# A change to a kernel

A Trainium2 kernel in Tile. Each change is traced through the code before it is run; then its result is given, and at the end why.

## The inputs

The reference program's inputs, by name, type and shape:

~~~text
x: float32 [3125, 256]
src: int32 [53125]
dst: int32 [53125]
edge_weight: float32 [53125]
L0_gnn_W0: float32 [128, 256]
L0_gnn_b0: float32 [128]
L0_gnn_W1: float32 [128, 128]
L0_gnn_b1: float32 [128]
L0_mix_wq: float32 [256, 256]
L0_mix_wk: float32 [256, 256]
L0_mix_wv: float32 [256, 256]
L0_mix_wo: float32 [256, 256]
L0_mix_bo: float32 [256]
L0_mix_ln_k_g: float32 [64]
L0_mix_ln_k_b: float32 [64]
L0_mix_ln_v_g: float32 [64]
L0_mix_ln_v_b: float32 [64]
L0_ffn_gate_w: float32 [256, 8]
L0_ffn_gate_b: float32 [8]
L0_ffn_w1: float32 [8, 256, 1024]
L0_ffn_b1: float32 [8, 1024]
L0_ffn_w2: float32 [8, 1024, 256]
L0_ffn_b2: float32 [8, 256]
~~~

## The kernel

This version passes the check below.

~~~python
from contextlib import ExitStack
import concourse.bass as bass
import concourse.tile as tile
from concourse import mybir
from concourse.masks import make_identity
from concourse._compat import with_exitstack
FP = mybir.dt.float32
BF = mybir.dt.bfloat16
I32 = mybir.dt.int32
AF = mybir.ActivationFunctionType
ALU = mybir.AluOpType
AX = mybir.AxisListType
PSUM = bass.MemoryType.PSUM
P = 128
N = 3125
D = 256
HD = 128
NE = 53125
NT = 25
NP = NT * P
LAST = N - (NT - 1) * P
SW = 512
STRIPS = [(0, 4), (4, 4), (8, 4), (12, 4), (16, 4), (20, 3), (23, 2)]
EL = 125
EK = NE // EL
EW = 5
NWIN = EK // EW
DUMP = NP * NP
GR = 5
NG = N // GR
GC = 125
NC = NG // GC
SLOT = 128
CA = NP // P
GP = GR * CA
GB = 16
NEXP = 8
CAP = 489
CT = [(j * P, min(P, CAP - j * P)) for j in range((CAP + P - 1) // P)]
F = 1024
FC = F // P
XROWS = NEXP * CAP
FAR = 1 << 20
XW = 2 * D + 2
EPS = 1e-5
FMAX = 3.4028234663852886e38
def rows_all(ap, offset, n):
    return bass.AP(tensor=ap.tensor, offset=ap.offset + offset, ap=[[0, P], [1, n]])
@with_exitstack
def gps_layer(ctx: ExitStack, tc: tile.TileContext, a: dict, out: bass.AP):
    nc = tc.nc
    both = nc.dram_tensor("adj", [2, NP * NP + EW * P, 1], FP, kind="Internal").ap()
    adj = both[0]
    keys = nc.dram_tensor("keys", [NE], FP, kind="Internal").ap()
    xbuf = nc.dram_tensor("xbuf", [XROWS, XW], FP, kind="Internal").ap()
    adj_rows = adj[0 : NP * NP].rearrange("(c r) one -> c (r one)", r=NP)
    const = ctx.enter_context(tc.tile_pool(name="const", bufs=1))
    keep = ctx.enter_context(tc.tile_pool(name="keep", bufs=1))
    small = ctx.enter_context(tc.tile_pool(name="small", bufs=3))
    ps_acc = ctx.enter_context(tc.tile_pool(name="ps_acc", bufs=2, space=PSUM))
    ps_mm = ctx.enter_context(tc.tile_pool(name="ps_mm", bufs=2, space=PSUM))
    def acc(side):
        return ps_acc.tile([P, SW], FP, tag=f"acc{side % 2}", name=f"acc{side % 2}")
    mm_pools = [ps_mm]
    def mm():
        mm_pools.append(mm_pools.pop(0))
        return mm_pools[-1].tile([P, SW], FP, tag="mm", name="mm")
    ident = const.tile([P, P], FP)
    make_identity(nc, ident)
    eps_t = const.tile([P, 1], FP)
    nc.vector.memset(eps_t, EPS)
    xa = keep.tile([P, NT, D], FP, tag="xa", name="xa")
    xn = keep.tile([P, NT, D], FP, tag="xn", name="xn")
    def load_tiles(dst, src, t0, t1):
        full = min(t1, NT - 1)
        if full > t0:
            nc.scalar.dma_start(
                dst[:, t0:full, :], src[t0 * P : full * P, :].rearrange("(t p) d -> p t d", p=P)
            )
        if t1 == NT:
            nc.scalar.dma_start(dst[:LAST, NT - 1, :], src[(NT - 1) * P : N, :])
    def inv_sqrt(dst, var, nt):
        v = small.tile([P, 4], FP, tag="nv", name="nv")[:, :nt]
        h = small.tile([P, 4], I32, tag="nh", name="nh")[:, :nt]
        t = small.tile([P, 4], FP, tag="nt", name="nt")[:, :nt]
        nc.vector.tensor_scalar(v, var, EPS, None, op0=ALU.add)
        nc.vector.tensor_scalar(h, v.bitcast(I32), 1, None, op0=ALU.arith_shift_right)
        nc.vector.tensor_scalar(
            dst.bitcast(I32), h, -1.0, float(0x5F3759DF), op0=ALU.mult, op1=ALU.add
        )
        for _ in range(3):
            nc.vector.scalar_tensor_tensor(t, dst, -0.5, dst, op0=ALU.mult, op1=ALU.mult)
            nc.vector.tensor_tensor(t, t, v, ALU.mult)
            nc.vector.scalar_tensor_tensor(dst, t, 1.5, dst, op0=ALU.add, op1=ALU.mult)
    def layer_norm(dst, src, nt):
        mv = small.tile([P, 4, 2], FP, tag="mv", name="mv")
        for j in range(nt):
            st = small.tile([P, 6], FP, tag="st", name="st")
            nc.vector.bn_stats(st, src[:, j, :])
            nc.vector.bn_aggr(mv[:, j, :], st)
        rs = small.tile([P, 4], FP, tag="rs", name="rs")
        nc.scalar.activation(rs[:, :nt], mv[:, :nt, 1], AF.Sqrt, bias=eps_t, scale=1.0)
        nc.vector.reciprocal(rs[:, :nt], rs[:, :nt])
        for j in range(nt):
            nc.vector.tensor_scalar(
                dst[:, j, :], src[:, j, :], mv[:, j, 0:1], rs[:, j : j + 1],
                op0=ALU.subtract, op1=ALU.mult,
            )
    def transposed(dst, src, nt):
        for d in range(2):
            pt = mm()
            for j in range(nt):
                nc.tensor.transpose(
                    pt[:, j * P : (j + 1) * P], src[:, j, d * P : (d + 1) * P], ident
                )
            nc.scalar.copy(dst[:, d, : nt * P], pt[:, : nt * P])
    def softmax(dst, src, nt, w):
        mx = small.tile([P, 4], FP, tag="mx", name="mx")
        nc.vector.tensor_reduce(mx[:, :nt], src, AX.X, ALU.max)
        nc.vector.tensor_tensor(
            dst, src, mx[:, :nt, None].to_broadcast([P, nt, w]), ALU.subtract
        )
        nc.scalar.activation(dst, dst, AF.Exp)
        sm = small.tile([P, 4], FP, tag="sm", name="sm")
        nc.vector.tensor_reduce(sm[:, :nt], dst, AX.X, ALU.add)
        nc.vector.reciprocal(sm[:, :nt], sm[:, :nt])
        nc.vector.tensor_tensor(
            dst, dst, sm[:, :nt, None].to_broadcast([P, nt, w]), ALU.mult
        )
    def general():
        with ExitStack() as ph:
            build = ph.enter_context(tc.tile_pool(name="g_build", bufs=1))
            wide = ph.enter_context(tc.tile_pool(name="g_wide", bufs=4))
            junk = ph.enter_context(tc.tile_pool(name="g_junk", bufs=2))
            win = ph.enter_context(tc.tile_pool(name="g_win", bufs=4))
            zero = build.tile([P, NP], FP)
            nc.vector.memset(zero, 0.0)
            def key_of(dst, t_src, t_dst):
                ri = build.tile([EL, EK], I32, tag="ri", name="ri")
                ci = build.tile([EL, EK], I32, tag="ci", name="ci")
                nc.sync.dma_start(ri, t_src)
                nc.sync.dma_start(ci, t_dst)
                rf = build.tile([EL, EK], FP, tag="rf", name="rf")
                cf = build.tile([EL, EK], FP, tag="cf", name="cf")
                nc.vector.tensor_copy(rf, ri)
                nc.vector.tensor_copy(cf, ci)
                nc.vector.scalar_tensor_tensor(
                    dst, cf, float(NP), rf, op0=ALU.mult, op1=ALU.add
                )
            key_f = build.tile([EL, EK], FP)
            key_of(key_f, a["src"], a["dst"])
            nc.sync.dma_start(keys.rearrange("(p k) -> p k", k=EK), key_f)
            key_c = build.tile([EL, EK], FP)
            key_of(key_c, a["src_c"], a["dst_c"])
            di = build.tile([EL, EK], I32)
            nc.gpsimd.iota(
                di.rearrange("p (w j) -> p w j", j=EW), pattern=[[0, NWIN], [EL, EW]],
                base=DUMP, channel_multiplier=1,
            )
            to_dump = build.tile([EL, EK], FP)
            nc.vector.tensor_copy(to_dump, di)
            nc.vector.tensor_sub(to_dump, to_dump, key_c)
            ei = build.tile([EL, EW * EL], I32)
            nc.gpsimd.iota(ei, pattern=[[1, EW * EL]], base=0, channel_multiplier=-1)
            later = build.tile([EL, EW * EL], BF)
            nc.vector.tensor_scalar(later, ei, 0.0, None, op0=ALU.is_gt)
            sums = build.tile([EL, EK], FP)
            idx = build.tile([EL, EK], I32)
            for t in range(NT):
                nc.gpsimd.dma_start(adj_rows[t * P : (t + 1) * P, :], zero)
            nc.gpsimd.dma_start(
                adj[NP * NP :].rearrange("(p f) one -> p (f one)", p=P), zero[:, :EW]
            )
            def window(w):
                kb = wide.tile([P, EW * EL], FP, tag="kb", name="kb")
                vb = wide.tile([P, EW * EL], FP, tag="vb", name="vb")
                nc.sync.dma_start(kb, rows_all(keys, w * EW * EL, EW * EL))
                nc.sync.dma_start(vb, rows_all(a["edge_weight"], w * EW * EL, EW * EL))
                seen = win.tile([EL, EW], FP, tag="seen", name="seen")
                for j in range(EW):
                    k = w * EW + j
                    key = key_c[:, k : k + 1]
                    n = (j + 1) * EL
                    jk = junk.tile([EL, EW * EL], FP, tag="jk", name="jk")
                    nc.vector.scalar_tensor_tensor(
                        jk[:, :n], kb[:EL, :n], key, vb[:EL, :n], op0=ALU.is_equal, op1=ALU.mult,
                        accum_out=sums[:, k : k + 1],
                    )
                    n = (EW - j) * EL
                    jb = junk.tile([EL, EW * EL], BF, tag="jb", name="jb")
                    nc.vector.scalar_tensor_tensor(
                        jb[:, :n], kb[:EL, j * EL :], key, later[:, :n], op0=ALU.is_equal,
                        op1=ALU.mult, accum_out=seen[:, j : j + 1],
                    )
                cols = slice(w * EW, (w + 1) * EW)
                nc.vector.scalar_tensor_tensor(
                    seen, seen, 0.0, to_dump[:, cols], op0=ALU.is_gt, op1=ALU.mult
                )
                nc.vector.tensor_add(idx[:, cols], seen, key_c[:, cols])
                for k in range(w * EW, (w + 1) * EW):
                    sc = nc.gpsimd.indirect_dma_start(
                        out=adj,
                        out_offset=bass.IndirectOffsetOnAxis(ap=idx[:, k : k + 1], axis=0),
                        in_=sums[:, k : k + 1],
                        in_offset=None,
                        compute_op=ALU.add,
                    )
                    if k > w * EW:
                        tc.declare_no_dep(
                            sc.ins, group=f"window{w}", reason="cells of a window are distinct"
                        )
                    tc.add_to_no_dep_group(f"window{w}", sc.ins)
            for w in range(NWIN):
                window(w)
    att_scope = ctx.enter_context(ExitStack())
    xt_pool = att_scope.enter_context(tc.tile_pool(name="xt_pool", bufs=1, side="right"))
    xnT = xt_pool.tile([P, 2, NP], FP)
    CH = 5
    def load_part(pool, s, q):
        t0, nt = STRIPS[s]
        c0, w = t0 * P, min(nt * P, N - t0 * P)
        at = pool.tile([P, CH, SW], FP, tag="at", name="at")
        r0, full = q * CH * P, min(CH, (N - q * CH * P) // P)
        nc.sync.dma_start(
            at[:, :full, :w],
            adj_rows[r0 : r0 + full * P, c0 : c0 + w].rearrange("(c p) r -> p c r", p=P),
        )
        if full < CH:
            nc.sync.dma_start(at[:LAST, full, :w], adj_rows[r0 + full * P : N, c0 : c0 + w])
        return at
    def multiply(ps, stationary, s, c, a_rows):
        t0, nt = STRIPS[s]
        w = min(nt * P, N - t0 * P)
        k = P if c < NT - 1 else LAST
        for d in range(len(ps)):
            nc.tensor.matmul(
                ps[d][:, :w], stationary(c, d)[:k], a_rows[:k, :w],
                start=(c == 0), stop=(c == NT - 1),
            )
    def xn_block(c, d):
        return xn[:, c, d * P : (d + 1) * P]
    with ExitStack() as ph:
        build = ph.enter_context(tc.tile_pool(name="build", bufs=1))
        early = ExitStack()
        find = early.enter_context(tc.tile_pool(name="find", bufs=1))
        prep = early.enter_context(tc.tile_pool(name="prep", bufs=NC))
        tab_i = find.tile([EL, EK + 1], I32)
        tab = find.tile([EL, EK + 2], FP)
        nc.sync.dma_start(tab_i[:, :EK], a["dst"])
        nc.sync.dma_start(tab_i[: EL - 1, EK : EK + 1], a["dst"][1:, 0:1])
        nc.vector.memset(tab[:, EK : EK + 1], 1e9)
        nc.vector.memset(xa[:, NT - 1, :], 0.0)
        load_tiles(xa, a["x"], 0, 4)
        load_tiles(xa, a["x"], 4, NT)
        fi = find.tile([P, 1], I32)
        nc.gpsimd.iota(fi, pattern=[[0, 1]], base=0, channel_multiplier=EK)
        ti = find.tile([P, NG], I32)
        nc.gpsimd.iota(ti, pattern=[[GR, NG]], base=0, channel_multiplier=0)
        gi = find.tile([P, NC], I32)
        nc.gpsimd.iota(gi, pattern=[[GR * GC, NC]], base=0, channel_multiplier=GR)
        si = find.tile([P, P], I32)
        nc.gpsimd.iota(si, pattern=[[1, P]], base=0, channel_multiplier=0)
        thr = find.tile([P, NG], FP)
        nc.vector.tensor_copy(thr, ti)
        g_thr = build.tile([P, NC], FP)
        nc.vector.tensor_copy(g_thr, gi)
        steps_f = build.tile([P, P], FP)
        nc.vector.tensor_copy(steps_f, si)
        ones_f = find.tile([P, EK], FP)
        nc.vector.memset(ones_f, 1.0)
        nc.vector.tensor_copy(tab[:, :EK], tab_i[:, :EK])
        nc.vector.tensor_copy(tab[: EL - 1, EK : EK + 1], tab_i[: EL - 1, EK : EK + 1])
        nc.vector.tensor_copy(tab[:, EK + 1 :], fi[:EL])
        part = find.tile([EL, NG], FP)
        nc.vector.tensor_scalar(part, thr[:EL], tab[:, EK : EK + 1], None, op0=ALU.is_le)
        nc.vector.scalar_tensor_tensor(
            part, thr[:EL], tab[:, 0:1], part, op0=ALU.is_gt, op1=ALU.mult
        )
        start = find.tile([GC, NC], FP)
        lt = find.tile([GC, EK], FP)
        first = find.tile([GC, NC], FP)
        for c in range(NC):
            p = mm()
            nc.tensor.matmul(
                p[:GC, : EK + 2], part[:, c * GC : (c + 1) * GC], tab, start=True, stop=True
            )
            nc.vector.scalar_tensor_tensor(
                lt, p[:GC, :EK], g_thr[:GC, c : c + 1], ones_f[:GC], op0=ALU.is_lt,
                op1=ALU.mult, accum_out=start[:, c : c + 1],
            )
            nc.vector.tensor_copy(first[:, c : c + 1], p[:GC, EK + 1 : EK + 2])
        some = find.tile([GC, NC], FP)
        nc.vector.tensor_scalar(some, g_thr[:GC], 0.0, None, op0=ALU.is_gt)
        nc.vector.tensor_tensor(start, start, some, ALU.mult)
        nc.vector.tensor_add(start, start, first)
        nc.vector.tensor_scalar(
            start, start, float(NE - SLOT), 0.0, op0=ALU.min, op1=ALU.max
        )
        start_i = find.tile([GC, NC], I32)
        nc.vector.tensor_copy(start_i, start)
        sources, targets = (
            a[x].rearrange("p (k one) -> (p k) one", one=1) for x in ("src", "dst")
        )
        weights = a["edge_weight"].rearrange("(e one) -> e one", one=1)
        edge = build.tile([P, 4, NG], FP)
        matched = find.tile([GC, NC], FP)
        runs = []
        for c in range(NC):
            q = prep.tile([GC, 4, SLOT], FP, tag="q", name="q")
            ends = prep.tile([GC, 2, SLOT], I32, tag="ends", name="ends")
            for dst, of in (
                (ends[:, 0, :], sources), (ends[:, 1, :], targets), (q[:, 3, :], weights)
            ):
                nc.gpsimd.indirect_dma_start(
                    out=dst,
                    out_offset=None,
                    in_=of,
                    in_offset=bass.IndirectOffsetOnAxis(ap=start_i[:, c : c + 1], axis=0),
                )
            runs.append((q, ends))
        for s in range(len(STRIPS)):
            t0, nt = STRIPS[s]
            c0, w = t0 * P, nt * P
            layer_norm(xn[:, t0 : t0 + nt, :], xa[:, t0 : t0 + nt, :], nt)
            transposed(xnT[:, :, c0 : c0 + w], xn[:, t0 : t0 + nt, :], nt)
        for c, (q, ends) in enumerate(runs):
            cut = prep.tile([GC, 2, SLOT], I32, tag="cut", name="cut")
            nc.vector.tensor_scalar(
                cut[:, 0, :], ends[:, 0, :], 7, None, op0=ALU.arith_shift_right
            )
            nc.vector.tensor_scalar(
                cut[:, 1, :], ends[:, 0, :], 127, None, op0=ALU.bitwise_and
            )
            nc.vector.tensor_tensor(
                q[:, 0, :], ends[:, 1, :], g_thr[:GC, c : c + 1].to_broadcast([GC, SLOT]),
                ALU.subtract,
            )
            nc.vector.tensor_copy(q[:, 1:3, :], cut)
            hit = prep.tile([GC, SLOT], FP, tag="hit", name="hit")
            nc.vector.tensor_scalar(hit, q[:, 0, :], float(GR) - 0.5, None, op0=ALU.is_lt)
            nc.vector.scalar_tensor_tensor(
                hit, q[:, 0, :], -0.5, hit, op0=ALU.is_gt, op1=ALU.mult,
                accum_out=matched[:, c : c + 1],
            )
            pt = mm()
            for i in range(4):
                nc.tensor.transpose(
                    pt[:, i * GC : (i + 1) * GC], q[:, i, :], ident[:GC, :GC]
                )
            nc.scalar.copy(
                edge[:, :, c * GC : (c + 1) * GC],
                pt[:, : 4 * GC].rearrange("p (i g) -> p i g", g=GC),
            )
        total = mm()
        nc.tensor.matmul(total[:1, :NC], ones_f[:GC, 0:1], matched, start=True, stop=True)
        found = find.tile([1, 1], FP)
        nc.vector.tensor_reduce(found, total[:1, :NC], AX.X, ALU.add)
        found_i = keep.tile([1, 1], I32, tag="found", name="found")
        nc.vector.tensor_copy(found_i, found)
        early.close()
        side_i = keep.tile([1, 1], I32, tag="side", name="side")
        nc.vector.tensor_scalar(side_i, found, float(NE), None, op0=ALU.is_lt)
        found_v = nc.values_load(found_i[0:1, 0:1], min_val=0, max_val=NE)
        with tc.If(found_v < NE):
            general()
        side = nc.sync.value_load(side_i[0:1, 0:1], min_val=0, max_val=1)
        ps_b = ph.enter_context(tc.tile_pool(name="ps_b", bufs=2, space=PSUM))
        sel = ph.enter_context(tc.tile_pool(name="sel", bufs=3))
        stage = ph.enter_context(tc.tile_pool(name="stage", bufs=2))
        first_a = ph.enter_context(tc.tile_pool(name="first_a", bufs=2))
        ps_0 = [acc(0) for _ in range(2)]
        def batch(g0):
            ng = min(GB, NG - g0)
            row, blk, cell, val = (edge[:, i, g0 : g0 + ng, None] for i in range(4))
            in_row = sel.tile([P, GB, GR], FP, tag="in_row", name="in_row")[:, :ng]
            nc.vector.tensor_tensor(
                in_row, steps_f[:, None, :GR].to_broadcast([P, ng, GR]),
                row.to_broadcast([P, ng, GR]), ALU.is_equal,
            )
            nc.vector.tensor_tensor(in_row, in_row, val.to_broadcast([P, ng, GR]), ALU.mult)
            in_blk = sel.tile([P, GB, CA], FP, tag="in_blk", name="in_blk")[:, :ng]
            nc.vector.tensor_tensor(
                in_blk, steps_f[:, None, :CA].to_broadcast([P, ng, CA]),
                blk.to_broadcast([P, ng, CA]), ALU.is_equal,
            )
            lhs = sel.tile([P, GB, GR, CA], FP, tag="lhs", name="lhs")[:, :ng]
            nc.vector.tensor_tensor(
                lhs, in_row[:, :, :, None].to_broadcast([P, ng, GR, CA]),
                in_blk[:, :, None, :].to_broadcast([P, ng, GR, CA]), ALU.mult,
            )
            rhs = sel.tile([P, GB, P], FP, tag="rhs", name="rhs")[:, :ng]
            nc.vector.tensor_tensor(
                rhs, steps_f[:, None, :].to_broadcast([P, ng, P]),
                cell.to_broadcast([P, ng, P]), ALU.is_equal,
            )
            st = stage.tile([P, GB, P], FP, tag="st", name="st_rows")
            for j0 in range(0, ng, 4):
                nj = min(4, ng - j0)
                p = ps_b.tile([P, SW], FP, tag="b", name="b") if j0 % 8 else acc(1)
                for j in range(nj):
                    nc.tensor.matmul(
                        p[:GP, j * P : (j + 1) * P], lhs[:, j0 + j], rhs[:, j0 + j],
                        start=True, stop=True,
                    )
                nc.scalar.copy(
                    st[:GP, j0 : j0 + nj, :],
                    p[:GP, : nj * P].rearrange("p (g b) -> p g b", b=P),
                )
            rows = both[bass.ds(side, 1), g0 * GP * P : (g0 + ng) * GP * P, :].rearrange(
                "two (g p b) one -> p g (two b one)", p=GP, b=P
            )
            nc.sync.dma_start(rows[:112], st[:112, :ng, :])
            nc.sync.dma_start(rows[112:GP], st[112:GP, :ng, :])
        ready = []
        done = 0
        per = CH * P // GR // GB
        for w in range(0, NG, GB):
            batch(w)
            b = w // GB
            if b % per == 1 and b > per:
                q = b // per - 1
                at = load_part(first_a, 0, q)
                ready += [(q * CH + i, at[:, i, :]) for i in range(CH)]
            if ready and b % 2:
                c, rows = ready.pop(0)
                multiply(ps_0, xn_block, 0, c, rows)
        at = load_part(first_a, 0, NT // CH - 1)
        ready += [(NT - CH + i, at[:, i, :]) for i in range(CH)]
        for c, rows in ready:
            multiply(ps_0, xn_block, 0, c, rows)
    w0T = const.tile([P, 2, HD], FP)
    nc.sync.dma_start(w0T, a["w0T"].rearrange("(c p) n -> p c n", p=P))
    w1T = const.tile([P, HD], FP)
    nc.sync.dma_start(w1T, a["w1T"])
    b0 = const.tile([P, 1], FP)
    nc.sync.dma_start(b0, a["b0"].rearrange("(p one) -> p one", one=1))
    b1 = const.tile([P, HD], FP)
    nc.sync.dma_start(b1, rows_all(a["b1"], 0, HD))
    gate_w = const.tile([P, 2, NEXP], FP)
    nc.sync.dma_start(gate_w, a["gate_w"].rearrange("(c p) n -> p c n", p=P))
    gate_b = const.tile([P, NEXP], FP)
    nc.sync.dma_start(gate_b, rows_all(a["gate_b"], 0, NEXP))
    f_b1 = const.tile([P, NEXP, FC], FP)
    nc.sync.dma_start(f_b1, a["f_b1"].rearrange("p (e f) -> p e f", f=FC))
    ones = const.tile([P, P], FP)
    nc.vector.memset(ones, 1.0)
    gate_c = const.tile([P, 2, NEXP], FP)
    pm = mm()
    for d in range(2):
        nc.tensor.matmul(pm[:, :NEXP], ones, gate_w[:, d, :], start=(d == 0), stop=(d == 1))
    nc.vector.scalar_tensor_tensor(
        gate_c, pm[:, None, :NEXP].to_broadcast([P, 2, NEXP]), -1.0 / D, gate_w,
        op0=ALU.mult, op1=ALU.add,
    )
    ri = const.tile([P, P], I32)
    nc.gpsimd.iota(ri, pattern=[[1, P]], base=0, channel_multiplier=-1)
    upto = const.tile([P, P], FP)
    nc.vector.tensor_scalar(upto, ri, 0.0, None, op0=ALU.is_ge)
    pi = const.tile([P, NEXP], I32)
    nc.gpsimd.iota(pi, pattern=[[-1, NEXP]], base=NEXP, channel_multiplier=0)
    rev = const.tile([P, NEXP], FP)
    nc.vector.tensor_copy(rev, pi)
    qi = const.tile([1, NEXP], I32)
    nc.gpsimd.iota(qi, pattern=[[CAP, NEXP]], base=-1, channel_multiplier=0)
    run = const.tile([P, NEXP], FP)
    nc.vector.memset(run, 0.0)
    nc.vector.tensor_copy(run[:1, :], qi)
    tok = const.tile([P, NT], I32)
    nc.gpsimd.iota(tok, pattern=[[P, NT]], base=0, channel_multiplier=1)
    s_idx = const.tile([P, NT], I32)
    gnn = ctx.enter_context(ExitStack())
    hold = gnn.enter_context(tc.tile_pool(name="hold", bufs=1))
    apool = gnn.enter_context(tc.tile_pool(name="apool", bufs=4))
    zpool = gnn.enter_context(tc.tile_pool(name="zpool", bufs=2))
    g_pool = att_scope.enter_context(tc.tile_pool(name="g_pool", bufs=1, side="right"))
    g = g_pool.tile([P, NT, HD], FP)
    att = att_scope.enter_context(tc.tile_pool(name="att", bufs=1, side="right"))
    w_kv = att.tile([P, 2, 2 * D], FP)
    w_q = att.tile([P, 2, D], FP)
    w_o = att.tile([P, 2, D], FP)
    ln_g = att.tile([P, 8, 64], FP)
    ln_b = att.tile([P, 8, 64], FP)
    b_o = att.tile([P, D], FP)
    kvT = att.tile([P, 2, P], FP)
    kvo = att.tile([P, 2, D], FP)
    w_mix = att.tile([P, 2, D], FP)
    nc.scalar.dma_start(w_kv, a["wkv"].rearrange("(c p) n -> p c n", p=P))
    nc.scalar.dma_start(w_q, a["wq"].rearrange("(c p) n -> p c n", p=P))
    nc.scalar.dma_start(w_o, a["woT"].rearrange("(c p) n -> p c n", p=P))
    nc.scalar.dma_start(b_o, rows_all(a["bo"], 0, D))
    for i, (gain, bias) in enumerate((("ln_k_g", "ln_k_b"), ("ln_v_g", "ln_v_b"))):
        for dst, name in ((ln_g, gain), (ln_b, bias)):
            v = a[name]
            nc.scalar.dma_start(
                dst[:, 4 * i : 4 * i + 4, :],
                bass.AP(tensor=v.tensor, offset=v.offset, ap=[[0, P], [0, 4], [1, 64]]),
            )
    nc.vector.memset(kvT, 0.0)
    kvp = att_scope.enter_context(tc.tile_pool(name="kvp", bufs=2, side="right"))
    hT = hold.tile([P, 2, NP], FP)
    nc.vector.memset(hT[:, :, N:], 0.0)
    empty = hold.tile([P, XW], FP)
    nc.vector.memset(empty, 0.0)
    nc.vector.memset(empty[:, 2 * D + 1 : 2 * D + 2].bitcast(I32), NP)
    n = NEXP * CAP // P
    nc.gpsimd.dma_start(
        xbuf[: n * P, :].rearrange("(p t) d -> p t d", p=P),
        empty[:, None, :].to_broadcast([P, n, XW]),
    )
    nc.gpsimd.dma_start(xbuf[n * P :, :], empty[: NEXP * CAP - n * P, :])
    def spmm(s, stationary, n, between=lambda i: None):
        ps = [acc(s) for _ in range(n)]
        for q in range(NT // CH):
            at = load_part(apool, s, q)
            for i in range(CH):
                multiply(ps, stationary, s, q * CH + i, at[:, i, :])
            between(s * (NT // CH) + q)
        return ps
    ps_kv = att_scope.enter_context(tc.tile_pool(name="ps_kv", bufs=1, space=PSUM))
    pk = [ps_kv.tile([P, P], FP, tag=f"kv{hp}", name=f"pk{hp}") for hp in range(2)]
    def kv_tile(t):
        pkv = mm()
        for d in range(2):
            nc.tensor.matmul(
                pkv, xnT[:, d, t * P : (t + 1) * P], w_kv[:, d, :],
                start=(d == 0), stop=(d == 1),
            )
        p3 = pkv.rearrange("p (h d) -> p h d", d=64)
        mean = small.tile([P, 8], FP, tag="kmean", name="kmean")
        nc.vector.tensor_reduce(mean, p3, AX.X, ALU.add)
        nc.vector.tensor_scalar_mul(mean, mean, 1.0 / 64.0)
        kv = kvp.tile([P, 8, 64], FP, tag="kv", name="kv")
        nc.vector.tensor_tensor(
            kv, p3, mean[:, :, None].to_broadcast([P, 8, 64]), ALU.subtract
        )
        sq = kvp.tile([P, 8, 64], FP, tag="sq", name="sq")
        nc.scalar.activation(sq, kv, AF.Square, scale=0.125)
        rs = small.tile([P, 8], FP, tag="krs", name="krs")
        nc.vector.tensor_reduce(rs, sq, AX.X, ALU.add)
        nc.scalar.activation(rs, rs, AF.Sqrt, bias=eps_t, scale=1.0)
        nc.vector.reciprocal(rs, rs)
        nc.vector.tensor_tensor(kv, kv, rs[:, :, None].to_broadcast([P, 8, 64]), ALU.mult)
        nc.vector.tensor_tensor(kv, kv, ln_g, ALU.mult)
        nc.vector.tensor_tensor(kv, kv, ln_b, ALU.add)
        n = P if t < NT - 1 else LAST
        for hp in range(2):
            nc.tensor.matmul(
                pk[hp], kv[:n, 4 + 2 * hp : 6 + 2 * hp, :], kv[:n, 2 * hp : 2 * hp + 2, :],
                start=(t == 0), stop=(t == NT - 1),
            )
    def mix_weights():
        for hp in range(2):
            for s in range(2):
                r = slice(64 * s, 64 * s + 64)
                nc.vector.tensor_scalar_mul(kvT[r, hp, r], pk[hp][r, r], 1.0 / N)
        for hp in range(2):
            p = mm()
            nc.tensor.matmul(p[:, :D], kvT[:, hp, :], w_o[:, hp, :], start=True, stop=True)
            nc.vector.tensor_copy(kvo[:, hp, :], p[:, :D])
        for i in range(2):
            p = mm()
            for hp in range(2):
                nc.tensor.matmul(
                    p[:, :D], w_q[:, hp, i * P : (i + 1) * P], kvo[:, hp, :],
                    start=(hp == 0), stop=(hp == 1),
                )
            nc.vector.tensor_copy(w_mix[:, i, :], p[:, :D])
    def mix_tiles(t0, nt):
        p = mm()
        for j in range(nt):
            for d in range(2):
                nc.tensor.matmul(
                    p[:, j * D : (j + 1) * D],
                    xnT[:, d, (t0 + j) * P : (t0 + j + 1) * P], w_mix[:, d, :],
                    start=(d == 0), stop=(d == 1),
                )
        x = xa[:, t0 : t0 + nt, :]
        nc.vector.tensor_tensor(
            x, x, p[:, : nt * D].rearrange("p (t d) -> p t d", d=D), ALU.add
        )
        nc.vector.tensor_tensor(x, x, b_o[:, None, :].to_broadcast([P, nt, D]), ALU.add)
    steps = []
    for t in range(NT):
        steps.append(lambda t=t: kv_tile(t))
    steps += [mix_weights] + [None] * 2
    steps += [lambda t=t: mix_tiles(t, min(2, NT - t)) for t in range(0, NT, 2)]
    def beside(i):
        if i < len(steps) and steps[i]:
            steps[i]()
    for s, (t0, nt) in enumerate(STRIPS):
        c0, w = t0 * P, min(nt * P, N - t0 * P)
        ps = spmm(s, xn_block, 2, lambda i: beside(i - NT // CH)) if s else ps_0
        nc.vector.tensor_copy(hT[:, 0, c0 : c0 + w], ps[0][:, :w])
        nc.scalar.copy(hT[:, 1, c0 : c0 + w], ps[1][:, :w])
        pg = mm()
        for j in range(nt):
            for d in range(2):
                nc.tensor.matmul(
                    pg[:, j * HD : (j + 1) * HD],
                    hT[:, d, c0 + j * P : c0 + (j + 1) * P], w0T[:, d, :],
                    start=(d == 0), stop=(d == 1),
                )
        nc.vector.tensor_copy(
            g[:, t0 : t0 + nt, :], pg[:, : nt * HD].rearrange("p (t d) -> p t d", d=HD)
        )
    late = keep.tile([P, NT, D], FP, tag="xn", name="late")
    s0, h_hi = late[:, :, :HD], late[:, :, HD:]
    def padded(p, t0, nt, func, **how):
        w = min(nt * P, N - t0 * P)
        zT = zpool.tile([P, SW], FP, tag="zT", name="zT")
        if w < nt * P:
            nc.vector.memset(zT[:, w : nt * P], 0.0)
        nc.scalar.activation(zT[:, :w], p[:, :w], func, **how)
        return zT
    for s, (t0, nt) in enumerate(STRIPS):
        (p,) = spmm(s, lambda c, d: g[:, c, :], 1, lambda i: beside(i + (len(STRIPS) - 1) * NT // CH))
        zT = padded(p, t0, nt, AF.Identity, bias=b0, scale=1.0)
        pz = mm()
        for j in range(nt):
            nc.tensor.transpose(
                pz[:, j * P : (j + 1) * P], zT[:, j * P : (j + 1) * P], ident
            )
        softmax(
            s0[:, t0 : t0 + nt, :], pz[:, : nt * P].rearrange("p (t d) -> p t d", d=HD), nt, HD
        )
        lo = zpool.tile([P, 4, HD], FP, tag="lo", name="lo")
        for j in range(0, nt, 2):
            m = min(2, nt - j)
            t = t0 + j
            pt = mm()
            for i in range(m):
                for d in range(2):
                    nc.tensor.transpose(
                        pt[:, i * D + d * P : i * D + (d + 1) * P],
                        hT[:, d, (t + i) * P : (t + i + 1) * P], ident,
                    )
            h3 = pt[:, : m * D].rearrange("p (t d) -> p t d", d=D)
            nc.scalar.copy(h_hi[:, t : t + m, :], h3[:, :, HD:])
            nc.vector.tensor_tensor(
                lo[:, j : j + m, :], h3[:, :, :HD], s0[:, t : t + m, :], ALU.add
            )
        nc.scalar.activation(lo[:, :nt, :], lo[:, :nt, :], AF.Tanh)
        x = xa[:, t0 : t0 + nt, :HD]
        nc.vector.tensor_tensor(x, x, lo[:, :nt, :], ALU.add)
    att_scope.close()
    mm_pools.append(ctx.enter_context(tc.tile_pool(name="ps_m2", bufs=2, space=PSUM)))
    wts = ctx.enter_context(tc.tile_pool(name="wts", bufs=2, side="right"))
    def expert_weights(e):
        w1 = wts.tile([P, 2, F], FP, tag="w1", name="w1")
        nc.scalar.dma_start(w1, a["f_w1"][e].rearrange("(c p) f -> p c f", p=P))
        w2 = wts.tile([P, FC, D], FP, tag="w2", name="w2")
        nc.scalar.dma_start(w2, a["f_w2"][e].rearrange("(c p) d -> p c d", p=P))
        b2 = wts.tile([P, D], FP, tag="b2", name="b2")
        nc.scalar.dma_start(b2, rows_all(a["f_b2"], e * D, D))
        return w1, w2, b2
    ahead = [expert_weights(e) for e in range(2)]
    strip = gnn.enter_context(tc.tile_pool(name="strip", bufs=2))
    rpool = gnn.enter_context(tc.tile_pool(name="rpool", bufs=3))
    for s, (t0, nt) in enumerate(STRIPS):
        tiles = slice(t0, t0 + nt)
        def st(tag):
            return small.tile([P, 4, NEXP], FP, tag=tag, name=tag)[:, :nt, :]
        def st1(tag):
            return small.tile([P, 4], FP, tag=tag, name=tag)[:, :nt]
        def wide_(v):
            return v[:, :, None].to_broadcast([P, nt, NEXP])
        rows = rpool.tile([P, 4, XW], FP, tag="rows", name="rows")[:, :nt, :]
        x = rows[:, :, D : 2 * D]
        nc.scalar.copy(x[:, :, :HD], xa[:, tiles, :HD])
        nc.gpsimd.tensor_copy(rows[:, :, 2 * D + 1].bitcast(I32), tok[:, tiles])
        stats = small.tile([P, 4, 2, 6], FP, tag="stats", name="stats")
        for j in range(nt):
            nc.vector.bn_stats(stats[:, j, 0, :], x[:, j, :HD])
        (p,) = spmm(s, lambda c, d: s0[:, c, :], 1)
        zT = padded(p, t0, nt, AF.Copy)
        pz = mm()
        for j in range(nt):
            nc.tensor.matmul(
                pz[:, j * HD : (j + 1) * HD], zT[:, j * P : (j + 1) * P], w1T,
                start=True, stop=True,
            )
        s1 = strip.tile([P, 4, HD], FP, tag="s1", name="s1")[:, :nt, :]
        nc.vector.tensor_tensor(
            s1, pz[:, : nt * HD].rearrange("p (t d) -> p t d", d=HD),
            b1[:, None, :].to_broadcast([P, nt, HD]), ALU.add,
        )
        mx = st1("mx1")
        nc.vector.tensor_reduce(mx, s1, AX.X, ALU.max, negate=True)
        sm = st1("sm1")
        for j in range(nt):
            nc.scalar.activation(
                s1[:, j, :], s1[:, j, :], AF.Exp, bias=mx[:, j : j + 1], scale=1.0,
                accum_out=sm[:, j : j + 1],
            )
        nc.vector.reciprocal(sm, sm)
        for j in range(nt):
            nc.vector.scalar_tensor_tensor(
                s1[:, j, :], s1[:, j, :], sm[:, j : j + 1], h_hi[:, t0 + j, :],
                op0=ALU.mult, op1=ALU.add,
            )
        nc.scalar.activation(s1, s1, AF.Tanh)
        nc.vector.tensor_tensor(x[:, :, HD:], xa[:, tiles, HD:], s1, ALU.add)
        xT = strip.tile([P, 2, SW], FP, tag="xT", name="xT")
        transposed(xT, x, nt)
        pg = mm()
        for j in range(nt):
            for d in range(2):
                nc.tensor.matmul(
                    pg[:, j * NEXP : (j + 1) * NEXP], xT[:, d, j * P : (j + 1) * P],
                    gate_c[:, d, :], start=(d == 0), stop=(d == 1),
                )
        mv = small.tile([P, 4, 2], FP, tag="mv", name="mv")[:, :nt, :]
        for j in range(nt):
            nc.vector.bn_stats(stats[:, j, 1, :], x[:, j, HD:])
            nc.vector.bn_aggr(mv[:, j, :], stats[:, j, :, :])
        rs = st1("rs2")
        inv_sqrt(rs, mv[:, :, 1], nt)
        logit = st("logit")
        nc.vector.tensor_tensor(
            logit, pg[:, : nt * NEXP].rearrange("p (t e) -> p t e", e=NEXP), wide_(rs), ALU.mult
        )
        nc.vector.tensor_tensor(
            logit, logit, gate_b[:, None, :].to_broadcast([P, nt, NEXP]), ALU.add
        )
        top = st1("top")
        nc.vector.tensor_reduce(top, logit, AX.X, ALU.max)
        oh = st("oh")
        nc.vector.tensor_tensor(oh, logit, wide_(top), ALU.is_ge)
        nc.vector.tensor_tensor(oh, oh, rev[:, None, :].to_broadcast([P, nt, NEXP]), ALU.mult)
        first = st1("first")
        nc.vector.tensor_reduce(first, oh, AX.X, ALU.max)
        nc.vector.tensor_tensor(oh, oh, wide_(first), ALU.is_equal)
        pp = mm()[:, : nt * NEXP]
        p3 = pp.rearrange("p (t e) -> p t e", e=NEXP)
        nc.tensor.matmul(
            pp, ones, run[:, None, :].to_broadcast([P, nt, NEXP]), start=True, stop=False
        )
        for j in range(nt - 1):
            nc.tensor.matmul(
                p3[:, j + 1 :, :], ones,
                oh[:, j : j + 1, :].to_broadcast([P, nt - 1 - j, NEXP]), start=False, stop=False,
            )
        nc.tensor.matmul(pp, upto, oh, start=False, stop=True)
        nmr = st1("nmr")
        nc.vector.scalar_tensor_tensor(
            nmr, mv[:, :, 0], -1.0, rs, op0=ALU.mult, op1=ALU.mult
        )
        for j in range(nt):
            nc.scalar.activation(
                rows[:, j, :D], x[:, j, :], AF.Identity, bias=nmr[:, j : j + 1],
                scale=rs[:, j : j + 1],
            )
        nc.vector.tensor_tensor(logit, logit, wide_(top), ALU.subtract)
        nc.scalar.activation(logit, logit, AF.Exp)
        end = st1("end")
        nc.vector.tensor_scalar(
            end, first, -float(CAP), float((NEXP + 1) * CAP), op0=ALU.mult, op1=ALU.add
        )
        took = st("took")
        nc.vector.tensor_tensor(took, oh, p3, ALU.mult)
        row = st1("row")
        nc.vector.tensor_reduce(row, took, AX.X, ALU.add)
        nc.vector.tensor_tensor(end, row, end, ALU.is_ge)
        nc.vector.scalar_tensor_tensor(
            s_idx[:, tiles], end, float(FAR), row, op0=ALU.mult, op1=ALU.add
        )
        sm = st1("sm2")
        nc.vector.tensor_reduce(sm, logit, AX.X, ALU.add)
        nc.vector.reciprocal(rows[:, :, 2 * D], sm)
        for j in range(nt):
            nc.vector.tensor_tensor(run, run, oh[:, j, :], ALU.add)
        for j in range(nt):
            t = t0 + j
            n = P if t < NT - 1 else LAST
            sc = nc.gpsimd.indirect_dma_start(
                out=xbuf,
                out_offset=bass.IndirectOffsetOnAxis(ap=s_idx[:n, t : t + 1], axis=0),
                in_=rows[:n, j, :],
                in_offset=None,
                bounds_check=XROWS - 1,
                oob_is_err=False,
            )
            tc.declare_no_dep(sc.ins, group="slots", reason="tokens have rows of their own")
            tc.add_to_no_dep_group("slots", sc.ins)
        full = min(nt, NT - 1 - t0)
        nc.sync.dma_start(
            out[t0 * P : (t0 + full) * P, :].rearrange("(t p) d -> p t d", p=P), x[:, :full, :]
        )
        if full < nt:
            nc.sync.dma_start(out[(t0 + full) * P : N, :], x[:LAST, full, :])
    gnn.close()
    with ExitStack() as ph:
        ffn = ph.enter_context(tc.tile_pool(name="ffn", bufs=2))
        fin = ph.enter_context(tc.tile_pool(name="fin", bufs=3))
        fc1 = ph.enter_context(tc.tile_pool(name="fc1", bufs=1))
        lim = fc1.tile([P, 3], FP)
        nc.vector.memset(lim[:, 0:1], 1e4)
        nc.vector.memset(lim[:, 1:2], -1e4)
        nc.vector.memset(lim[:, 2:3], 0.0)
        for e in range(NEXP):
            w1, w2, b2 = ahead[e] if e < 2 else expert_weights(e)
            r0, r1 = e * CAP, (e + 1) * CAP
            rw = r0 + CT[-1][0]
            xe = ffn.tile([P, 4, XW], FP, tag="xe", name="xe")
            nc.sync.dma_start(xe[:, :3, :], xbuf[r0:rw, :].rearrange("(t p) d -> p t d", p=P))
            nc.sync.dma_start(xe[: CT[-1][1], 3, :], xbuf[rw:r1, :])
            xeT = ffn.tile([P, 2, CAP], FP, tag="xeT", name="xeT")
            for d in range(2):
                pt = mm()
                for j, (c0, n) in enumerate(CT):
                    nc.tensor.transpose(
                        pt[:, c0 : c0 + n], xe[:n, j, d * P : (d + 1) * P], ident[:n, :n]
                    )
                nc.scalar.copy(xeT[:, d, :], pt[:, :CAP])
            hm = ffn.tile([P, FC, CAP], FP, tag="hm", name="hm")
            for f in range(FC):
                p = acc(f)
                for d in range(2):
                    nc.tensor.matmul(
                        p[:, :CAP], w1[:, d, f * P : (f + 1) * P], xeT[:, d, :],
                        start=(d == 0), stop=(d == 1),
                    )
                nc.scalar.activation(
                    hm[:, f, :], p[:, :CAP], AF.Relu, bias=f_b1[:, e, f : f + 1], scale=1.0
                )
            for j, (c0, n) in enumerate(CT):
                p = mm()
                for f in range(FC):
                    nc.tensor.matmul(
                        p[:n, :D], hm[:, f, c0 : c0 + n], w2[:, f, :],
                        start=(f == 0), stop=(f == FC - 1),
                    )
                y = fin.tile([P, D], FP, tag="y", name="y")[:n]
                nc.vector.tensor_tensor(y, p[:n, :D], b2[:n], ALU.add)
                nc.scalar.activation(y, y, AF.Copy, scale=xe[:n, j, 2 * D : 2 * D + 1])
                for i in range(3):
                    mk = fin.tile([P, D], I32, tag="mk", name="mk")[:n]
                    if i == 0:
                        nc.vector.tensor_scalar(mk, y, FMAX, None, op0=ALU.is_gt)
                    elif i == 1:
                        nc.vector.tensor_scalar(mk, y, -FMAX, None, op0=ALU.is_lt)
                    else:
                        nc.vector.tensor_tensor(mk, y, y, ALU.not_equal)
                    nc.vector.copy_predicated(y, mk, lim[:n, i : i + 1].to_broadcast([n, D]))
                nc.vector.tensor_tensor(y, y, xe[:n, j, D : 2 * D], ALU.add)
                sc = nc.gpsimd.indirect_dma_start(
                    out=out,
                    out_offset=bass.IndirectOffsetOnAxis(
                        ap=xe[:n, j, 2 * D + 1 : 2 * D + 2].bitcast(I32), axis=0
                    ),
                    in_=y,
                    in_offset=None,
                    bounds_check=N - 1,
                    oob_is_err=False,
                )
                tc.declare_no_dep(sc.ins, group="out", reason="tokens have rows of their own")
                tc.add_to_no_dep_group("out", sc.ins)
def kernel(**inputs):
    import numpy as np
    import concourse.bacc as bacc
    from concourse.bass_utils import run_bass_kernel_spmd
    v = {k: np.asarray(x) for k, x in inputs.items()}
    by_column = lambda x: x.reshape(EK, EL).T
    laid = {
        "x": v["x"],
        "src": v["src"].reshape(EL, EK),
        "dst": v["dst"].reshape(EL, EK),
        "src_c": by_column(v["src"]),
        "dst_c": by_column(v["dst"]),
        "edge_weight": v["edge_weight"],
        "w0T": v["L0_gnn_W0"].T,
        "b0": v["L0_gnn_b0"],
        "w1T": v["L0_gnn_W1"].T,
        "b1": v["L0_gnn_b1"],
        "wq": v["L0_mix_wq"],
        "wkv": np.concatenate([v["L0_mix_wk"].T, v["L0_mix_wv"].T], axis=1),
        "woT": v["L0_mix_wo"].T,
        "bo": v["L0_mix_bo"],
        "ln_k_g": v["L0_mix_ln_k_g"],
        "ln_k_b": v["L0_mix_ln_k_b"],
        "ln_v_g": v["L0_mix_ln_v_g"],
        "ln_v_b": v["L0_mix_ln_v_b"],
        "gate_w": v["L0_ffn_gate_w"],
        "gate_b": v["L0_ffn_gate_b"],
        "f_w1": v["L0_ffn_w1"],
        "f_b1": v["L0_ffn_b1"].reshape(NEXP, FC, P).transpose(2, 0, 1).reshape(P, NEXP * FC),
        "f_w2": v["L0_ffn_w2"],
        "f_b2": v["L0_ffn_b2"].reshape(NEXP * D),
    }
    nc = bacc.Bacc("TRN2", target_bir_lowering=False, num_devices=1)
    arrays, args = {}, {}
    for name, x in laid.items():
        x = np.ascontiguousarray(x)
        arrays[f"in_{name}"] = x
        args[name] = nc.dram_tensor(
            f"in_{name}", x.shape, mybir.dt.from_np(x.dtype), kind="ExternalInput"
        ).ap()
    out = nc.dram_tensor("out_0", (N, D), FP, kind="ExternalOutput").ap()
    with tile.TileContext(nc) as tc:
        gps_layer(tc, args, out)
    r = run_bass_kernel_spmd(nc, [arrays], core_ids=[0])
    return r.results[0]["out_0"]
~~~

## The check

Each version is built for the chip and then run in the instruction-level simulator with its race detector on. The run must end, and the outputs must be finite and agree with the reference within bounds. A version can fail by a data race, a semaphore race, a deadlock, NaN or inf, wrong values, a read of memory that it has not written, or a refusal by the build. The simulator fills memory that was never written with NaN and refuses most reads of bytes that still belong to an earlier tile. Tile gives a tile its slot at its first write; tiles of one tag take their slots in the order in which the code first writes them, while other ready work may be reordered; a deadlock over slots is found when the kernel is built.

## Change 1, to the kernel above

~~~diff
--- before.py
+++ after.py
@@ -40,6 +40,7 @@
 F = 1024
 FC = F // P
 XROWS = NEXP * CAP
+FILL = 3
 FAR = 1 << 20
 XW = 2 * D + 2
 EPS = 1e-5
@@ -49,8 +50,7 @@
 @with_exitstack
 def gps_layer(ctx: ExitStack, tc: tile.TileContext, a: dict, out: bass.AP):
     nc = tc.nc
-    both = nc.dram_tensor("adj", [2, NP * NP + EW * P, 1], FP, kind="Internal").ap()
-    adj = both[0]
+    adj = nc.dram_tensor("adj", [NP * NP + EW * P, 1], FP, kind="Internal").ap()
     keys = nc.dram_tensor("keys", [NE], FP, kind="Internal").ap()
     xbuf = nc.dram_tensor("xbuf", [XROWS, XW], FP, kind="Internal").ap()
     adj_rows = adj[0 : NP * NP].rearrange("(c r) one -> c (r one)", r=NP)
@@ -358,12 +358,6 @@
         found_i = keep.tile([1, 1], I32, tag="found", name="found")
         nc.vector.tensor_copy(found_i, found)
         early.close()
-        side_i = keep.tile([1, 1], I32, tag="side", name="side")
-        nc.vector.tensor_scalar(side_i, found, float(NE), None, op0=ALU.is_lt)
-        found_v = nc.values_load(found_i[0:1, 0:1], min_val=0, max_val=NE)
-        with tc.If(found_v < NE):
-            general()
-        side = nc.sync.value_load(side_i[0:1, 0:1], min_val=0, max_val=1)
         ps_b = ph.enter_context(tc.tile_pool(name="ps_b", bufs=2, space=PSUM))
         sel = ph.enter_context(tc.tile_pool(name="sel", bufs=3))
         stage = ph.enter_context(tc.tile_pool(name="stage", bufs=2))
@@ -406,13 +400,12 @@
                     st[:GP, j0 : j0 + nj, :],
                     p[:GP, : nj * P].rearrange("p (g b) -> p g b", b=P),
                 )
-            rows = both[bass.ds(side, 1), g0 * GP * P : (g0 + ng) * GP * P, :].rearrange(
-                "two (g p b) one -> p g (two b one)", p=GP, b=P
+            rows = adj[g0 * GP * P : (g0 + ng) * GP * P, :].rearrange(
+                "(g p b) one -> p g (b one)", p=GP, b=P
             )
             nc.sync.dma_start(rows[:112], st[:112, :ng, :])
             nc.sync.dma_start(rows[112:GP], st[112:GP, :ng, :])
         ready = []
-        done = 0
         per = CH * P // GR // GB
         for w in range(0, NG, GB):
             batch(w)
@@ -428,6 +421,26 @@
         ready += [(NT - CH + i, at[:, i, :]) for i in range(CH)]
         for c, rows in ready:
             multiply(ps_0, xn_block, 0, c, rows)
+    gnn = ctx.enter_context(ExitStack())
+    hold = gnn.enter_context(tc.tile_pool(name="hold", bufs=1))
+    hT = hold.tile([P, 2, NP], FP)
+    nc.vector.memset(hT[:, :, N:], 0.0)
+    def to_hT(s, ps):
+        t0, nt = STRIPS[s]
+        c0, w = t0 * P, min(nt * P, N - t0 * P)
+        nc.vector.tensor_copy(hT[:, 0, c0 : c0 + w], ps[0][:, :w])
+        nc.scalar.copy(hT[:, 1, c0 : c0 + w], ps[1][:, :w])
+    to_hT(0, ps_0)
+    found_v = nc.values_load(found_i[0:1, 0:1], min_val=0, max_val=NE)
+    with tc.If(found_v < NE):
+        general()
+        with tc.tile_pool(name="again", bufs=2) as again:
+            ps_0 = [acc(0) for _ in range(2)]
+            for q in range(NT // CH):
+                at = load_part(again, 0, q)
+                for i in range(CH):
+                    multiply(ps_0, xn_block, 0, q * CH + i, at[:, i, :])
+            to_hT(0, ps_0)
     w0T = const.tile([P, 2, HD], FP)
     nc.sync.dma_start(w0T, a["w0T"].rearrange("(c p) n -> p c n", p=P))
     w1T = const.tile([P, HD], FP)
@@ -468,8 +481,6 @@
     tok = const.tile([P, NT], I32)
     nc.gpsimd.iota(tok, pattern=[[P, NT]], base=0, channel_multiplier=1)
     s_idx = const.tile([P, NT], I32)
-    gnn = ctx.enter_context(ExitStack())
-    hold = gnn.enter_context(tc.tile_pool(name="hold", bufs=1))
     apool = gnn.enter_context(tc.tile_pool(name="apool", bufs=4))
     zpool = gnn.enter_context(tc.tile_pool(name="zpool", bufs=2))
     g_pool = att_scope.enter_context(tc.tile_pool(name="g_pool", bufs=1, side="right"))
@@ -497,17 +508,6 @@
             )
     nc.vector.memset(kvT, 0.0)
     kvp = att_scope.enter_context(tc.tile_pool(name="kvp", bufs=2, side="right"))
-    hT = hold.tile([P, 2, NP], FP)
-    nc.vector.memset(hT[:, :, N:], 0.0)
-    empty = hold.tile([P, XW], FP)
-    nc.vector.memset(empty, 0.0)
-    nc.vector.memset(empty[:, 2 * D + 1 : 2 * D + 2].bitcast(I32), NP)
-    n = NEXP * CAP // P
-    nc.gpsimd.dma_start(
-        xbuf[: n * P, :].rearrange("(p t) d -> p t d", p=P),
-        empty[:, None, :].to_broadcast([P, n, XW]),
-    )
-    nc.gpsimd.dma_start(xbuf[n * P :, :], empty[: NEXP * CAP - n * P, :])
     def spmm(s, stationary, n, between=lambda i: None):
         ps = [acc(s) for _ in range(n)]
         for q in range(NT // CH):
@@ -589,9 +589,9 @@
             steps[i]()
     for s, (t0, nt) in enumerate(STRIPS):
         c0, w = t0 * P, min(nt * P, N - t0 * P)
-        ps = spmm(s, xn_block, 2, lambda i: beside(i - NT // CH)) if s else ps_0
-        nc.vector.tensor_copy(hT[:, 0, c0 : c0 + w], ps[0][:, :w])
-        nc.scalar.copy(hT[:, 1, c0 : c0 + w], ps[1][:, :w])
+        if s:
+            ps = spmm(s, xn_block, 2, lambda i: beside(i - NT // CH))
+            to_hT(s, ps)
         pg = mm()
         for j in range(nt):
             for d in range(2):
@@ -603,6 +603,18 @@
         nc.vector.tensor_copy(
             g[:, t0 : t0 + nt, :], pg[:, : nt * HD].rearrange("p (t d) -> p t d", d=HD)
         )
+        if s == FILL:
+            empty = hold.tile([P, XW], FP)
+            nc.vector.tensor_scalar(
+                empty, hT[:, 0, FILL * SW : FILL * SW + XW], 0.0, 0.0, op0=ALU.is_lt, op1=ALU.mult
+            )
+            nc.vector.memset(empty[:, 2 * D + 1 : 2 * D + 2].bitcast(I32), NP)
+            n = NEXP * CAP // P
+            nc.gpsimd.dma_start(
+                xbuf[: n * P, :].rearrange("(p t) d -> p t d", p=P),
+                empty[:, None, :].to_broadcast([P, n, XW]),
+            )
+            nc.gpsimd.dma_start(xbuf[n * P :, :], empty[: NEXP * CAP - n * P, :])
     late = keep.tile([P, NT, D], FP, tag="xn", name="late")
     s0, h_hi = late[:, :, :HD], late[:, :, HD:]
     def padded(p, t0, nt, func, **how):
~~~

### Trace

**1. The hunks.**
- a. Adds `FILL = 3`.
- b. DRAM `adj` loses its second half; `both` is gone.
- c. Removes `side_i`, `side` and the early `tc.If` around `general()`.
- d. `batch` always stores to `adj`, at static offsets.
- e. Drops the unused `done`.
- f. After the build block: opens `gnn` and `hold`, allocates `hT`, defines `to_hT`, calls `to_hT(0, ps_0)`. The `If` follows with `general()`, pool `again`, two new `acc0` tiles, strip 0 again and `to_hT`.
- g. Removes the old opening of `gnn` and `hold`.
- h. Removes the old `hT`, `empty` and the `xbuf` fill.
- i. The strip loop calls `to_hT` only for s > 0.
- j. At s == 3, `empty` is computed from `hT[:, 0, 1536 : 1536 + XW]`, then the `xbuf` fill runs.

**2. Hunks b to e: the stores of `batch`.** GP = 5·25 = 125, so one group covers 125·128 = 16000 elements, which is 5 rows of 3200. NG = 625 groups cover rows 0..3124. The last batch has g0 = 624, ng = 1, and ends at element 10,000,000, below NP·NP = 10,240,000. The pattern `"(g p b) one -> p g (b one)"` gives [125, ng, 128], matching `st[:GP, :ng, :]`. `load_part` reads rows up to N only: for q = 4, r0 = 2560, full = 565 // 128 = 4, then rows 3072..3124. All of these are written by batches. For q = 0 the load comes at b = 9 (per = 8), after batches 0..9 have written rows 0..799, and it needs rows 0..639. No name `side`, `both` or `done` is left in use. These hunks are in bounds and initialised.

**3. Hunk f: `general()` after the batches.** It zeroes `adj_rows` by DMA over rows that batches wrote and `load_part` read. The Trainium skill, "DMA: Bandwidth & Descriptors", states that two DMAs are not ordered by sharing a queue; only the completion semaphore orders them. These accesses all name the tensor `adj` at static ranges, so Tile's dependency tracking sees them, and `tc.If(found_v < NE)` is scheduled as one unit after them. `found_i` lives in `keep` and is written before `early.close()`, so the moved `values_load` reads written bytes. No unordered pair shows here.

**4. Hunk f: the `acc0` slots.** `ps_acc` has bufs=2, and the first `ps_0` holds both `acc0` slots. Does the second `ps_0` inside the `If` wait for ever? `to_hT(0, ps_0)` reads `ps[0]` and `ps[1]` before the `If`, and hunk i removes the later read of `ps_0`. Both slots are released before the block starts. The new group has `start=(c == 0)` and `stop=(c == NT - 1)` over c = 0..24, each tile in its own bank. VectorE reads `ps[0]` and ScalarE reads `ps[1]`, which are different banks. PSUM use at that point is 4 banks for `ps_acc` and 2 for `ps_mm`, since `ps_b` closed with `ph`. That is 6 of 8.

**5. Hunk f: SBUF inside the `If`.** Per partition: `xa` and `xn` 51200 B, `xnT` 25600 B, `hT` 25600 B, `empty` about 2 KiB. `general` adds `zero` 12800 B, ten [EL, 425] tiles of 1700 B, `ei` 2500 B, `later` 1250 B, `g_wide` 4·2·2500 B and `g_junk` 2·3750 B, about 61 KB. `const` holds about 5 KB. The total is near 170 KB, below about 208 KiB. The pools of `general` close before `again` (2·10240 B) opens. Later phases hold the same pools as before. `hold` still opens before `apool` and after `ph` closes, so the closing order of `gnn` is kept.

**6. Hunks g to i: writers of `hT`.** `to_hT(s, ps)` writes columns `c0 : c0 + w`. Strip 0 writes 0..511, strip 1 writes 512..1023, strip 2 writes 1024..1535, strip 3 (t0 = 12, nt = 4) writes 1536..2047, strip 4 writes 2048..2559. The last strip (t0 = 23) writes 2944..3124, and the memset covers 3125..3199. The `pg` matmuls at strip s read `c0 + j·P .. c0 + (j+1)·P` within that strip. For s = 0 those bytes come from `to_hT(0, ps_0)`. The matmul reads are covered.

**7. Hunk j: the read that makes `empty`.** The source is `hT[:, 0, FILL * SW : FILL * SW + XW]`. With SW = 512 and XW = 2·256 + 2 = 514, the columns are 1536..2049. Strip 3 ends at column 2047. Who writes columns 2048 and 2049 before this read? The line `nc.vector.tensor_copy(hT[:, 0, c0 : c0 + w], ps[0][:, :w])` writes them only at s = 4, which comes after the `if s == FILL` block in the code. Tile therefore records a write after this read, and that copy waits for the read on every schedule. The memset `hT[:, :, N:]` starts at 3125 and does not reach them. The `If` block writes only 0..511.

**8. What those bytes hold.** Columns 2048..2049 of `hT[:, 0]` lie at bytes 8192..8199 of the tile. `hold` opens right after `ph` closes, so it takes the space of the pool `build`: `g_thr` (20 B, padded), `steps_f` (512 B) and `edge` (4·625·4 = 10000 B). If `hold` starts where `build` started, byte 8192 falls inside `edge`, which was written by `nc.scalar.copy(edge[...])`. The exact addresses are not printed. Either the bytes still belong to an earlier tile or they were never written; in both cases `hT` has not written them. The simulator refuses most reads of an earlier tile's bytes.

**9. Could the values hide it?** The operation is `(x < 0) * 0.0`. A comparison yields 0 or 1 and the product is 0, so stale or NaN contents would most likely give 0 in `empty[:, 512:514]`. Column 513 is then overwritten by the memset with `NP`. Column 512 is the scale of padding rows, whose scatter index 3200 exceeds `bounds_check=N - 1` and is dropped. The output would be right if the read went through. The fault is the read itself, and the check counts it.

**10. The rest of hunk j.** Both operands are fp32 SBUF on VectorE with shape [128, 514]. `n = 3912 // 128 = 30`, leaving 72 rows for the second DMA. The name `n` does not disturb `spmm` or `kv_tile`, which bind their own. The fill precedes the first scatter in the code; that scatter declares no dependency only against group `"slots"`, which the fill does not join, so it waits for the fill. The removed block of hunk h took no wait that others needed.

**11. Forecast.** Steps 2 to 6 and 10 close. Step 7 finds a read of two `hT` columns ahead of their first write, certain on every schedule and independent of the branch. The space was just vacated by `build`, so a refused read of foreign or unwritten bytes is expected. A pass would need the simulator to let the read through, after which the zero product would mask it. The expected first failure is G.

Verdict before the run: it reads memory that it has not written, or goes out of bounds (chance of passing: 14 in 100).

### Result

The version read memory that it had not written, or went out of bounds.

~~~text
RuntimeError: Attempt to read data for sbuf tensor hT_1996 (id: 295) accessed memory that's potentially conflicting with
  - edge_153 (line 305, id: 27)
~~~

## Trying a fix

Step 7 found this fault: the source of `empty` reads columns 2048 and 2049 of `hT` before strip 4 writes them. The message's `hT_1996` is that tensor, and `edge_153` from line 305 is the earlier owner named in step 8.

~~~diff
--- before.py
+++ after.py
@@ -607,5 +607,6 @@
             empty = hold.tile([P, XW], FP)
             nc.vector.tensor_scalar(
-                empty, hT[:, 0, FILL * SW : FILL * SW + XW], 0.0, 0.0, op0=ALU.is_lt, op1=ALU.mult
+                empty, hT[:, 0, (FILL + 1) * SW - XW : (FILL + 1) * SW], 0.0, 0.0,
+                op0=ALU.is_lt, op1=ALU.mult
             )
             nc.vector.memset(empty[:, 2 * D + 1 : 2 * D + 2].bitcast(I32), NP)
~~~

The source becomes columns 1534..2047, still 514 wide. Strip 2 writes the first two and strip 3 the other 512, both ahead of the read, so the fill still waits for strip 3. Finite values give zero. No tile, slot or byte is added. The remaining risk is a second fault behind the stopped run, in the moved `If` or the later fill, but steps 3 to 6 and 10 find none. Chance of passing: 90 in 100.

The patched version passed the check.

The run confirms that the shifted slice removes the refused read and that no second fault stops this check; the patched version was not run on a chip. The patch cures the read and gives up no part of the change: the fill still waits for strip 3, and strip 2 is copied earlier in the code. Guarding the old slice with `s == FILL + 1` would also cover its columns, but tie the fill to strip 4.

## Why change 1 failed

The rule comes from the check: the simulator refuses most reads of bytes that the tile has not yet written and that still belong to an earlier tile. Before the change, `empty` came from a memset and read nothing, so no order against `hT` was needed.

By the code, only the checker objects (not run on a chip): the stale columns pass through `is_lt` and a product with 0.0, and step 9 gives what becomes of the result.

The trace in hindsight. Step 7 decided it, and it holds: the slice ends two columns past the last one that strip 3 writes.

Step 8 rested on a guess about addresses that are not printed ("If `hold` starts where `build` started"). The message names `edge` as the earlier tile, and the refusal settles the doubt of steps 9 and 11.

Steps 3 to 5 rested on Tile's tracking of `adj`, on the release of the `acc0` slots before `tc.If`, and on the space total. The patched version keeps those lines, so the build accepts them; no message shows whether the `If` body ran.

To carry over. When a memset is replaced by an operation that reads a buffer filled strip by strip, check that every column of the read slice has been written at that point in the code, the end of the slice included, even where the values are multiplied by zero.
